# A change to a kernel

A Trainium2 kernel in raw Bass. Each change is traced through the code before it is run; then its result is given, and at the end why.

## The inputs

From the reference program:

~~~python
kernel_name = 'mk_xattn_ffn_d2_seqx_r8_7a8386'
~~~

The reference program's inputs, by name, type and shape:

~~~text
x: float32 [8, 128, 128]
ctx_768: float32 [8, 128, 96]
L0_xattn_Wq: float32 [128, 512]
L0_xattn_Wk: float32 [96, 512]
L0_xattn_Wv: float32 [96, 512]
L0_xattn_Wo: float32 [512, 128]
L0_xattn_bo: float32 [128]
L0_ffn_Wg: float32 [128, 8]
L0_ffn_W1: float32 [8, 128, 256]
L0_ffn_W2: float32 [8, 128, 256]
L0_ffn_W3: float32 [8, 256, 128]
L1_xattn_Wq: float32 [128, 128]
L1_xattn_bq: float32 [128]
L1_xattn_Wk: float32 [96, 128]
L1_xattn_bk: float32 [128]
L1_xattn_Wv: float32 [96, 128]
L1_xattn_bv: float32 [128]
L1_xattn_Wo: float32 [128, 128]
L1_xattn_bo: float32 [128]
L1_ffn_k0: bool [256, 512]
L1_ffn_k1: bool [512, 512]
L1_ffn_k2: bool [512, 128]
L1_ffn_s0: float32 []
L1_ffn_s1: float32 []
L1_ffn_s2: float32 []
~~~

## The kernel

This version passes the check below. Parts that the changes do not touch are left out, as marked.

~~~python
from contextlib import ExitStack
import concourse.bass as bass
from concourse import mybir
F32 = mybir.dt.float32
F32R = mybir.dt.float32r
I32 = mybir.dt.int32
U32 = mybir.dt.uint32
U8 = mybir.dt.uint8
ALU = mybir.AluOpType
ACT = mybir.ActivationFunctionType
X = mybir.AxisListType.X
P = 128
NB = 8
NP = NB // 2
TG = 512
NT = NB * P // TG
C = 128
CK = 96
CK1 = CK + 1
H0, D0 = 8, 64
I0 = H0 * D0
NC0 = I0 // P
E = 8
HID = 256
NH = HID // P
H1, D1 = 16, 8
NG = 4
NS = 4
VW = 32
F1, F2 = 512, 512
EPS = 1e-5
RSQRT_SEED = 0x5F3759DF
def f32(ap):
    return ap.bitcast(F32)
def program(nc, a, out):
    with ExitStack() as ctx:
        def sb(name, shape, dt=F32):
            return ctx.enter_context(nc.sbuf_tensor(name, shape, dt))
        def sem(name):
            return ctx.enter_context(nc.semaphore(name))
# ... lines 41 to 84 left out
        top = sb("top", [P, NB, 8])
# ... lines 86 to 115 left out
        k_st = sb("k_st", [P, NG, NB * P], F32R)
# ... lines 117 to 136 left out
        v_a = qo[:, :, :, :].rearrange("p z a (b h d) -> p (z a b) h d", h=H1, d=VW)
        q_all = h_c[:, :, :, :].rearrange("p s k n -> p (s k n)").rearrange("p (g n) -> p g n", g=NG)
        top_w = probs[:, :, :, :].rearrange("p s h k -> p s (h k)")[:, :, 0:TG].rearrange("p s (g m) -> p s g m", g=NG)
        q_sh = h_a[:, 0, 0:2, :]
        p1T = probsT[:, :, :, :].rearrange("p a (r g) q -> p a r g q", r=2)
        h_b = k_st[:, :, :].rearrange("p (s g) (u n) -> p s (g u) n", s=2, u=2)
        D_ORDER = ([(0, 0, m) for m in range(4)] + [(1, 0, 0), (1, 0, 1), (1, 0, 2), (0, 1, 0), (0, 1, 1), (0, 1, 2),
                    (0, 1, 3), (1, 0, 3)] + [(1, 1, m) for m in range(4)] + [(2, 0, 0), (2, 1, 0)])
        h_at = {(0, 0): h_a, (0, 1): h_b, (1, 0): h_c, (1, 1): h_a}
        yT = oT[:, :, :]
        fin = v_st[:, :, :]
        ps = ctx.enter_context(nc.psum_tensor("ps", [P, 8, 512], F32))
        D_POOL = (0, 2, 8)
        D_BANK = (1, 0, 2, 3, 4, 5)
        ND = len(D_BANK)
        def lo_count(n):
            return sum((m in D_POOL) == (n in D_POOL) for m in range(n + 1))
        M0 = 6
        NK1 = 2 * NP
        LN_BANK = ((M0, 5), (4, M0 + 1), (3, M0 + 1), (0, M0 + 1))
        S_BANK, E_BANK, W_BANK = 0, 2, 4
        def q_bank(n):
            return n if n < NG else 5 + 2 * (n % 2)
        def t_bank(b):
            return 5 if b < NB - 1 else M0
        def o_cols(b):
            return (W_BANK, 0) if b < NB - 1 else (M0, P)
        ld_x, ld_ctx, ld_v0, ld_w0, ld_w1, ld_d = (sem(n) for n in ("ld_x", "ld_ctx", "ld_v0", "ld_w0", "ld_w1", "ld_d"))
        ld_up = [sem("ld_up0"), sem("ld_up1")]
        ld_down = [sem("ld_down0"), sem("ld_down1")]
        stored = sem("stored")
        const_ok, zeros_ok, split_w0, split_w1, masks = (sem(n) for n in (
            "const_ok", "zeros_ok", "split_w0", "split_w1", "masks"))
        pool_step = sem("pool_step")
# ... lines 171 to 175 left out
        a_q_ps, a_qe, a_qo, a_s, a_max, a_exp, a_pt_ps, a_pt_v, a_pt_a, a_o, a_rs, a_norm, a_oT, a_wo, a_x = (
            sem("a_" + n) for n in ("q_ps", "qe", "qo", "s", "max", "exp", "pt_ps", "pt_v", "pt_a", "o", "rs", "norm",
                                    "oT", "wo", "x"))
        g_T, g_lT, g_ps, g_lg, g_top, g_idx, g_f, g_d, g_e, g_s, g_w, g_pick, g_sel, g_ok = (
            sem("g_" + n) for n in ("T", "lT", "ps", "lg", "top", "idx", "f", "d", "e", "s", "w", "pick", "sel", "ok"))
        b_hi, b_lo, b_h, b_g, b_silu, b_u, b_y, b_acc = (
            sem("b_" + n) for n in ("hi", "lo", "h", "g", "silu", "u", "y", "acc"))
        k1_ps, k1_part, k1_st, v1_ps, v1_ok = (sem(n) for n in ("k1_ps", "k1_part", "k1_st", "v1_ps", "v1_ok"))
        c_q_ps, c_part, c_q, c_v, c_s, c_max, c_w, c_qa, c_st, c_exp, c_o, c_ov, c_ovT, c_rs, c_norm, \
            c_oT_ps, c_oT, c_wo, c_x = (
                sem("c_" + n) for n in ("q_ps", "part", "q", "v", "s", "max", "w", "qa", "st", "exp", "o",
                                        "ov", "ovT", "rs", "norm", "oT_ps", "oT", "wo", "x"))
        d_w, d_ps, d_relu_a, d_relu_v, d_yT, d_hi, d_lo, d_lo_p, d_y, d_yT_ps, d_x = (
            sem("d_" + n) for n in ("w", "ps", "relu_a", "relu_v", "yT", "hi", "lo", "lo_p", "y", "yT_ps", "x"))
        A = a
        def stacked(ap):
            return ap[:, :].rearrange("c (h p d) -> c h p d", p=NS, d=D1)
        def repeated(ap):
            return ap[:, :].rearrange("c (h d) -> c h d", d=D1).unsqueeze(2).to_broadcast([ap.shape[0], H1, NS, D1])
        def row(ap, n):
            return ap.rearrange("(o c) -> o c", o=1).to_broadcast([n, ap.shape[0]])
        block = ctx.enter_context(nc.Block())
        @block.sync
        def _(sp):
# ... lines 200 to 217 left out
            def load_up(e, buf):
                sp.dma_start(w12[:, buf, 0:HID], A["L0_ffn_W1"][bass.ds(e, 1)].rearrange("o p h -> p (o h)")).then_inc(ld_up[buf], 16)
                sp.dma_start(w12[:, buf, HID:2 * HID], A["L0_ffn_W2"][bass.ds(e, 1)].rearrange("o p h -> p (o h)")).then_inc(ld_up[buf], 16)
            def load_down(e, buf):
                sp.dma_start(w3[:, buf, :, :], A["L0_ffn_W3"][bass.ds(e, 1)].rearrange("o (k p) c -> p (o k) c", p=P)).then_inc(ld_down[buf], 16)
# ... lines 223 to 232 left out
            for t in range(NT):
                sp.wait_ge(d_x, t + 1)
                sp.dma_start(out[t * 4:t * 4 + 4].rearrange("b t c -> t b c"),
                             fin[:, t, :].rearrange("p (b c) -> p b c", c=C)).then_inc(stored, 16)
            sp.wait_ge(stored, 16 * NT)
        @block.gpsimd
        def _(pool):
            step = [0]
            def chain(ins):
                step[0] += 1
                ins.then_inc(pool_step, 1)
                pool.wait_ge(pool_step, step[0])
            def ln_root(s, t):
                pool.wait_ge(ln_seed, s)
                bs = slice(4 * t, 4 * t + 4)
                v, y, h, z = ve[:, bs], rs[:, bs], nt[:, bs], nu[:, bs]
                chain(pool.tensor_tensor(h, y, y, ALU.mult))
                chain(pool.tensor_tensor(h, h, v, ALU.mult))
                chain(pool.tensor_scalar(z, h, -10.0 / 3, None, ALU.add))
                chain(pool.tensor_tensor(z, z, h, ALU.mult))
                chain(pool.tensor_scalar(z, z, 5.0, None, ALU.add))
                chain(pool.tensor_tensor(y, z, y, ALU.mult))
                chain(pool.tensor_tensor(h, y, y, ALU.mult))
                chain(pool.tensor_tensor(h, h, v, ALU.mult))
                chain(pool.tensor_scalar(h, h, -0.5 * 0.375 ** 3, 1.5 * 0.375, ALU.mult, ALU.add))
                pool.tensor_tensor(y, h, y, ALU.mult).then_inc(ln_rs, 1)
            def ln_scale(s, t):
                pool.wait_ge(ln_rs, s)
                for b in range(4 * t, 4 * t + 4):
                    pool.tensor_scalar(xn[:, b, :], x_sb[:, b, :], meanvar[:, b, 0:1], rs[:, b:b + 1],
                                       ALU.subtract, ALU.mult).then_inc(ln_xn, 1)
# ... lines 264 to 275 left out
            for w, hi, lo in ((wk0, wk0_hi, wk0_lo), (wq0, wq0_hi, wq0_lo)):
                rows = w.shape[0]
                chain(pool.tensor_copy(hi[0:rows, :], w))
                pool.tensor_tensor(lo[0:rows, :], w, f32(hi[0:rows, :]), ALU.subtract).then_inc(split_w0, 1)
            pool.wait_ge(ld_x, 16)
            for b in range(NB):
# ... lines 282 to 284 left out
            def split_repeated(w, hi, lo):
                chain(pool.tensor_copy(stacked(hi), repeated(w)))
                chain(pool.tensor_tensor(stacked(lo), repeated(w), stacked(f32(hi)), ALU.subtract))
                chain(pool.memset(stacked(f32(hi))[:, :, NS - 1, :], 0.0))
                pool.memset(stacked(f32(lo))[:, :, NS - 1, :], 0.0).then_inc(split_w1, 1)
            pool.wait_ge(k0_ps, NC0 * NT)
            split_repeated(wk1, wk1_hi, wk1_lo)
            pool.wait_ge(split_w1, 1)
# ... lines 293 to 295 left out
            def split_expert(e, buf):
                pool.wait_ge(ld_up[buf], (e - buf) * 16 + 32)
                if not isinstance(e, int) or e >= 2:
                    pool.wait_ge(b_g, e * 4 - 4)
                pool.tensor_tensor(w12_hi[:, buf, :], w12[:, buf, :], zero[:, :].to_broadcast([P, 2 * HID]),
                                   ALU.add).then_inc(b_hi, 1)
                pool.wait_ge(b_hi, e + 1)
                pool.tensor_tensor(w12_lo[:, buf, :], w12[:, buf, :], f32(w12_hi[:, buf, :]), ALU.subtract).then_inc(b_lo, 1)
# ... lines 304 to 309 left out
            split_repeated(wq1, wq1_hi, wq1_lo)
            ln_root(1, 0)
            pool.wait_ge(a_wo, NB)
            with pool.Fori(1, E // 2) as i:
# ... lines 314 to 316 left out
            chain(pool.memset(qo[:, :, :, :], 0.0))
            chain(pool.memset(v_a[:, :, :, D1:D1 + 1], 1.0))
            pool.wait_ge(v1_ok, NT)
            pool.tensor_copy(v_a[:, :, :, 0:D1], v1.rearrange("p b (h d) -> p b h d", d=D1)).then_inc(c_v, 1)
            for b in range(NB):
                if b == 4:
                    ln_root(2, 1)
                    pool.wait_ge(ln_rs, 2)
                    chain(pool.tensor_tensor(nm[:, 4:NB], meanvar[:, 4:NB, 0], rs[:, 4:NB], ALU.mult))
                    pool.tensor_scalar(nm[:, 4:NB], nm[:, 4:NB], -1.0, None, ALU.mult).then_inc(ln_nm, 1)
                pool.wait_ge(ln_xn, 2 * NB + b + 1)
                pool.tensor_tensor(x_sb[:, b, :], x_sb[:, b, :], bo1[:, :], ALU.add).then_inc(xb1, 1)
            ln_root(3, 0)
            ln_scale(3, 0)
            for n in D_POOL:
                layer, t, m = D_ORDER[n]
                pool.wait_ge(d_hi, n + 1)
                pool.wait_ge(d_relu_a, n // 2 + 1)
                h = h_at[layer, t]
                pool.tensor_tensor(h[:, 1, m, :], relu[:, n % ND, :], f32(h[:, 0, m, :]), ALU.subtract).then_inc(d_lo_p, 1)
        @block.tensor
        def _(pe):
            def keep_clock(n, bank):
                for _ in range(2 * n):
                    pe.matmul(ps[:, bank, 0:P], ones[:, 0:1].to_broadcast([P, P]), ones[:, :], start=True, stop=True)
            def split3(dst, w_hi, w_lo, x_hi, x_lo, start=True, stop=True):
                pe.matmul(dst, w_hi, x_hi, start=start, stop=False)
                pe.matmul(dst, w_hi, x_lo, start=False, stop=False)
                return pe.matmul(dst, w_lo, x_hi, start=False, stop=stop)
            def ln_transposes(s, t):
                for k in range(4):
                    pe.wait_ge(ln_xn, NB * s + 4 * t + k + 1)
                    ins = pe.transpose(ps[:, LN_BANK[s][t], k * P:(k + 1) * P], xn[:, 4 * t + k, :], ident[:, :])
                ins.then_inc(ln_ps, 1)
            pe.wait_ge(const_ok, 1)
            keep_clock(8, 7)
            pe.wait_ge(const_ok, 2)
            pe.wait_ge(ld_ctx, 16)
# ... lines 355 to 365 left out
            def k0_keys(t, k, bank):
                sl = slice(t * TG, (t + 1) * TG)
                split3(ps[:, bank, :], wk0_hi[0:CK, k * P:(k + 1) * P], wk0_lo[0:CK, k * P:(k + 1) * P],
                       ctxT_hi[0:CK, sl], ctxT_lo[0:CK, sl]).then_inc(k0_ps, 1)
# ... lines 370 to 379 left out
            def a_queries(p):
                for m in range(2):
                    for k in (2 * m, 2 * m + 1):
                        ins = split3(ps[:, M0 + m, (k % 2) * 2 * P:(k % 2 + 1) * 2 * P],
                                     wq0_hi[:, k * P:(k + 1) * P], wq0_lo[:, k * P:(k + 1) * P],
                                     xT_hi[:, bass.ds(p * 2 * P, 2 * P)], xT_lo[:, bass.ds(p * 2 * P, 2 * P)])
                    ins.then_inc(a_q_ps, 1)
            def a_scores(p, j):
                for h in range(H0):
                    if j == 0 and h % 4 == 0:
                        pe.wait_ge(a_qe if h == 0 else a_qo, p + 1)
                    rows, k = slice(h % 2 * D0, (h % 2 + 1) * D0), h // 2
                    b = p * 2 + j
                    ins = pe.matmul(ps[:, 2 * j + h % 2, k * P:(k + 1) * P], q0[rows, k, j * P:(j + 1) * P],
                                    kT0[rows, k, b * P:(b + 1) * P], start=True, stop=True)
                ins.then_inc(a_s, 1)
# ... lines 396 to 415 left out
            def a_out(p, j, last):
                bank = (M0 if last else 4) + j
                pe.wait_ge(a_oT, p * 2 + j + 1)
                for k in range(NC0):
                    ins = pe.matmul(ps[:, bank, 0:C], oT[:, j, k * P:(k + 1) * P], wo0[:, k, :],
                                    start=(k == 0), stop=(k == NC0 - 1))
                ins.then_inc(a_wo, 1)
# ... lines 423 to 451 left out
            a_queries(0)
            pe.wait_ge(ctxT_ok, NT)
            k0_keys(1, 0, 4)
            pe.wait_ge(k0_ok_a, 2)
            pe.wait_ge(k0_ok_v, 2)
            a_scores(0, 0)
            pe.wait_ge(ln_lo, NT)
            pe.wait_ge(ln_hi, NT)
            k0_keys(1, 1, 5)
            a_scores(0, 1)
# ... lines 462 to 467 left out
            def k1_keys(i, m):
                for k in range(2):
                    gs, cols = slice((2 * m + k) * P, (2 * m + k + 1) * P), bass.ds(i * 2 * P, 2 * P)
                    ins = split3(ps[:, M0 + m, k * 2 * P:(k + 1) * 2 * P], wk1_hi[:, gs], wk1_lo[:, gs],
                                 ctxT_hi[:, cols], ctxT_lo[:, cols])
                ins.then_inc(k1_ps, 1)
            pe.wait_ge(masks, 4)
            def gate_logits(t):
                split3(ps[0:E, 5 - t, :], wg_hi[:, :], wg_lo[:, :],
                       xT_hi[:, t * TG:(t + 1) * TG], xT_lo[:, t * TG:(t + 1) * TG]).then_inc(g_T, 1)
# ... lines 478 to 487 left out
            def b_down(q, slot, buf, i):
                pe.wait_ge(ld_down[buf], i * 16 + 16)
                pe.wait_ge(b_u, q * NH + NH)
                for k in range(4):
                    for c in range(NH):
                        ins = pe.matmul(ps[:, 4 + slot, k * C:(k + 1) * C], uT[:, slot, c, k * P:(k + 1) * P],
                                        w3[:, buf, c, :], start=(c == 0), stop=(c == NH - 1))
                ins.then_inc(b_y, 1)
            pe.wait_ge(ln_lo, 2 + 1)
            pe.wait_ge(b_lo, 1)
            pe.wait_ge(v1_ok, NT)
            b_hidden(0, 0, 0)
            gate_logits(0)
# ... lines 501 to 503 left out
            keep_clock(3, 4)
            pe.wait_ge(ln_lo, 2 * NT)
            gate_logits(1)
            b_hidden(1, 0, 1, (0,))
            pe.wait_ge(g_lT, NT)
            for b in range(NB):
                ins = pe.transpose(ps[:, 5, b * E:(b + 1) * E], lgT[:, b * P:(b + 1) * P], ident[0:E, 0:E])
            ins.then_inc(g_ps, 1)
            b_hidden(1, 0, 1, (1,))
            def b_pair(i, last):
# ... lines 514 to 523 left out
                if last:
                    pe.wait_ge(b_lo, E)
                    b_hidden(i * 4 + 5, 1, 0)
                else:
                    b_hidden(i * 4 + 5, 0, 1)
                k1_keys(i + 1, 0)
# ... lines 530 to 538 left out
            b_down(q + 3, 1, 1, NP - 1)
            keep_clock(3, M0 + 1)
            ln_transposes(2, 0)
            k1_keys(NP - 1, 1)
            keep_clock(4, M0)
            def c_queries(n):
                g, t = n % NG, n // NG
                bank = q_bank(n)
                pe.wait_ge(ln_lo, 2 * NT + t + 1)
                pe.wait_ge(ln_hi, 2 * NT + t + 1)
                if n >= NG + 2:
                    pe.wait_ge(c_q, n - 1)
                gs, sl = slice(g * P, (g + 1) * P), slice(t * TG, (t + 1) * TG)
                split3(ps[:, bank, :], wq1_hi[:, gs], wq1_lo[:, gs], xT_hi[:, sl], xT_lo[:, sl], stop=False)
                pe.matmul(ps[:, bank, :], bq1_s[:, gs], ones_r[:, :], start=False, stop=True).then_inc(c_q_ps, 1)
            def c_scores(b, a):
                if a == 0 and b in (0, 4):
                    pe.wait_ge(c_q, NG * (b // 4 + 1))
                if 2 * b + a > 0:
                    pe.wait_ge(c_max, 2 * b + a)
                for g in range(NG):
                    for r in (2 * a, 2 * a + 1):
                        rows, bs = slice(32 * r, 32 * r + 32), slice(b * P, (b + 1) * P)
                        ins = pe.matmul(ps[:, S_BANK + r % 2, g * P:(g + 1) * P], q_all[rows, g, bs], k_st[rows, g, bs],
                                        start=True, stop=True, tile_position=(32 * r, 0))
                ins.then_inc(c_s, 1)
            def c_shifted(b, a):
                if a == 0:
                    pe.wait_ge(c_qa, b + 1)
                if 2 * b + a > 0:
                    pe.wait_ge(c_exp, 2 * b + a)
                for g in range(NG):
                    for r in (2 * a, 2 * a + 1):
                        rows = slice(32 * r, 32 * r + 32)
                        ins = pe.matmul(ps[:, E_BANK + r % 2, g * P:(g + 1) * P], k_st[rows, g, b * P:(b + 1) * P],
                                        q_sh[rows, b % 2, g * P:(g + 1) * P], start=True, stop=True,
                                        tile_position=(32 * r, 0))
                ins.then_inc(c_st, 1)
            def c_turn_max(b):
                pe.wait_ge(c_max, 2 * b + 2)
                if b >= 1:
                    pe.wait_ge(c_qa, b)
                if b >= 4:
                    pe.wait_ge(c_x, b - 3)
                for g in range(NG):
                    ins = pe.transpose(ps[:, W_BANK, g * P:(g + 1) * P], top_w[:, b % 2, g, :], ident[:, :])
                ins.then_inc(c_w, 1)
            def c_values(b, a):
                pe.wait_ge(c_exp, 2 * b + a + 1)
                if a == 0:
                    if b == 0:
                        pe.wait_ge(c_v, 1)
                    elif b == 1:
                        pe.wait_ge(c_q, NG * NT)
                    else:
                        pe.wait_ge(c_ov, b - 1)
                for r in range(2):
                    for g in range(NG):
                        ins = pe.matmul(ps[VW * g:VW * (g + 1), M0 + b % 2, (2 * a + r) * P:(2 * a + r + 1) * P],
                                        v_a[:, b, 4 * g + 2 * a + r, :], p1T[:, a, r, g, :], start=True, stop=True)
                ins.then_inc(c_o, 1)
            def c_tail(b, stage):
                bank = t_bank(b)
                if stage == 0:
                    pe.wait_ge(c_ov, b + 1)
                    if b == 0:
                        pe.wait_ge(c_q, NG * NT - 1)
                    else:
                        pe.wait_ge(c_oT, b)
                    for r in range(4):
                        ins = pe.transpose(ps[:, bank, r * P:(r + 1) * P], ov[:, r * P:(r + 1) * P], ident[:, :])
                    ins.then_inc(c_ovT, 1)
                elif stage == 1:
                    pe.wait_ge(c_norm, b + 1)
                    pe.transpose(ps[:, bank, 0:P], o1[:, :], ident[:, :]).then_inc(c_oT_ps, 1)
                else:
                    pe.wait_ge(c_oT, b + 1)
                    if b + 3 < NB:
                        pe.wait_ge(c_qa, b + 4)
                    elif b < NB - 1:
                        pe.wait_ge(c_x, b)
                    ob, oc = o_cols(b)
                    pe.matmul(ps[:, ob, oc:oc + C], o1T[:, :], wo1[:, :], start=True, stop=True).then_inc(c_wo, 1)
            def d_unit(n):
                layer, t, m = D_ORDER[n]
                sl, ms = slice(t * TG, (t + 1) * TG), slice(m * P, (m + 1) * P)
                if n == 0:
                    pe.wait_ge(d_w, 3)
                if layer == 0:
                    pe.wait_ge(ln_lo, 3 * NT + t + 1)
                    pe.wait_ge(ln_hi, 3 * NT + t + 1)
                    terms = [(d0_w[:, ms], xx[:, sl]) for xx in (xT_hi, xT_lo)]
                else:
                    w = d1_w if layer == 1 else d2_w
                    h = h_at[layer - 1, t]
                    terms = [(w[:, k, ms], h[:, part, k, :]) for k in range(4) for part in range(2)]
                if n == 4:
                    pe.wait_ge(c_x, NB - 1)
                if n >= ND:
                    pe.wait_ge(d_relu_a if n % 2 == 0 else d_relu_v, (n - ND) // 2 + 1)
                for i, (w_, x_) in enumerate(terms):
                    if n == 6 and i == 4:
                        ln_transposes(3, 1)
                    if layer > 0 and i % 2 == 0:
                        made = D_ORDER.index((layer - 1, t, i // 2))
                        pe.wait_ge(d_lo_p if made in D_POOL else d_lo, lo_count(made))
                    ins = pe.matmul(ps[:, D_BANK[n % ND], :], w_, x_, start=(i == 0), stop=(i == len(terms) - 1))
                ins.then_inc(d_ps, 1)
            def c_step(s):
                if s < NB:
                    c_shifted(s, 0)
                if s + 2 < NB:
                    c_scores(s + 2, 0)
                if s == 0:
                    c_queries(NG + 2)
                if s + 1 < NB:
                    c_turn_max(s + 1)
                if s >= 2:
                    c_tail(s - 2, 1)
                if 1 <= s <= NB:
                    c_values(s - 1, 1)
                if s == NB:
                    d_unit(0)
                if s < NB:
                    c_shifted(s, 1)
                if s + 2 < NB:
                    c_scores(s + 2, 1)
                if s < NB:
                    c_values(s, 0)
                if s == 0:
                    c_queries(NG + 3)
                if 1 <= s <= NB:
                    c_tail(s - 1, 0)
                if s == NB - 1:
                    ln_transposes(3, 0)
                if s >= NB:
                    d_unit(2 * (s - NB) + 1)
                if s >= 2:
                    c_tail(s - 2, 2)
                if s == NB:
                    d_unit(2)
            pe.wait_ge(masks, 13)
            for n in range(NG):
                c_queries(n)
            pe.wait_ge(k1_st, NK1)
            c_scores(0, 0)
            keep_clock(3, M0)
            c_scores(0, 1)
            ln_transposes(2, 1)
            keep_clock(3, M0)
            c_turn_max(0)
            c_scores(1, 0)
            c_queries(NG)
            c_scores(1, 1)
            c_queries(NG + 1)
            for s in range(NB + 2):
                c_step(s)
            keep_clock(6, M0 + 1)
            for n in range(4, len(D_ORDER)):
                d_unit(n)
            for t in range(NT):
                pe.wait_ge(d_yT, t + 1)
                for k in range(4):
                    ins = pe.transpose(ps[:, M0 + t, k * P:(k + 1) * P], yT[:, t, k * P:(k + 1) * P], ident[:, :])
                ins.then_inc(d_yT_ps, 1)
        @block.scalar
        def _(act):
            def table(function):
                act.activation(warm[:, :], zero[:, :], function)
            def ln_hi_copy(s, t):
                act.wait_ge(ln_ps, NT * s + t + 1)
                sl = slice(t * TG, (t + 1) * TG)
                act.activation(xT_hi[:, sl], ps[:, LN_BANK[s][t], :], ACT.Copy).then_inc(ln_hi, 1)
            for t in range(NT):
                act.wait_ge(ctxT_ps, t + 1)
                act.activation(ctxT[0:CK, t * TG:(t + 1) * TG], ps[0:CK, t, :], ACT.Copy).then_inc(ctxT_f, 1)
            act.wait_ge(const_ok, 3)
            act.wait_ge(ctxT_f, NT)
            for b in range(NB):
                act.wait_ge(v0_ps, b + 1)
                act.activation(v0[:, b, :], ps[:, 4 + b % 2, :], ACT.Copy).then_inc(v0_ok, 1)
                if b < NT:
                    sl = slice(b * TG, (b + 1) * TG)
                    act.activation(ctxT_hi[:, sl], ctxT[:, sl], ACT.Copy).then_inc(ctxT_h, 1)
            ln_hi_copy(0, 0)
            for k in (0, 2):
                act.wait_ge(k0_ps, k + 1)
                act.activation(kT0[:, k, 0:TG], ps[:, k, :], ACT.Copy).then_inc(k0_ok_a, 1)
            ln_hi_copy(0, 1)
            def a_query_copy(n):
                act.wait_ge(a_q_ps, n + 2)
                act.activation(q0[:, 2:4, :], ps[:, M0 + 1, :].rearrange("p (k t) -> p k t", k=2), ACT.Copy,
                               scale=D0 ** -0.5).then_inc(a_qo, 1)
            def a_exp_heads(p, j):
                act.wait_ge(a_max, p * 2 + j + 1)
                for h in range(H0):
                    ins = act.activation(probs[:, j, h, :], ps[:, 2 * j + h % 2, (h // 2) * P:(h // 2 + 1) * P], ACT.Exp,
                                         bias=negmax[:, j, h:h + 1], scale=1.0, accum_out=sums[:, j, h:h + 1])
                ins.then_inc(a_exp, 1)
            def a_oT_copy(p, j):
                act.wait_ge(a_o, p * 2 + j + 1)
                act.activation(oT[:, j, :], ps[:, M0 + j, :], ACT.Copy).then_inc(a_oT, 1)
            def a_probsT_copy(p, j):
                act.wait_ge(a_pt_ps, p * 2 + j + 1)
                for m in range(j, 2):
                    act.activation(probsT[:, j, 4 * m:4 * m + 4, :].rearrange("p h k -> p (h k)"), ps[:, 4 + m, :],
                                   ACT.Copy).then_inc(a_pt_a, 1)
# ... lines 746 to 771 left out
            def b_silu_step(q):
                for c in range(NH):
                    v = q * NH + c
                    act.wait_ge(b_h, v + 1)
                    if not (isinstance(q, int) and q == 0):
                        act.wait_ge(b_u, v - 1)
                    act.activation(silu[:, c, :], ps[:, c, :], ACT.Silu).then_inc(b_silu, 1)
            def k1_signed(i, m):
                act.wait_ge(k1_ps, i * 2 + (m + 1))
                act.activation(part[:, m, :], ps[:, M0 + m, :], ACT.Copy, scale=sign[:, 1:2]).then_inc(k1_part, 1)
            def gate_copy(t):
                act.wait_ge(g_T, t + 1)
                act.activation(lgT[:, t * TG:(t + 1) * TG], ps[0:E, 5 - t, :], ACT.Copy).then_inc(g_lT, 1)
# ... lines 785 to 803 left out
            table(ACT.Exp)
            def c_query_signed(n):
                act.wait_ge(c_q_ps, n + 1)
                if n >= 2:
                    act.wait_ge(c_q, n - 1)
                else:
                    act.wait_ge(k1_st, NK1 - 1 + n)
                act.activation(part[:, n % 2, :], ps[:, q_bank(n), :], ACT.Copy,
                               scale=sign[:, 0:1]).then_inc(c_part, 1)
            ln_hi_copy(2, 0)
            k1_signed(NP - 1, 1)
            for n in range(NG):
                c_query_signed(n)
            def c_exp_half(b, a):
                act.wait_ge(c_st, 2 * b + a + 1)
                act.activation(p1T[:, a, :, :, :].rearrange("p r g q -> p r (g q)"), ps[:, E_BANK:E_BANK + 2, :], ACT.Exp,
                               scale=D1 ** -0.5).then_inc(c_exp, 1)
            def c_tail(b, stage):
                if stage == 0:
                    act.wait_ge(c_o, 2 * b + 2)
                    act.activation(ov[:, :], ps[:, M0 + b % 2, :], ACT.Copy).then_inc(c_ov, 1)
                else:
                    act.wait_ge(c_oT_ps, b + 1)
                    act.activation(o1T[:, :], ps[:, t_bank(b), 0:P], ACT.Copy).then_inc(c_oT, 1)
            def c_step(s):
                if s < NB:
                    c_exp_half(s, 0)
                if s == 0:
                    c_query_signed(NG + 2)
                if 1 <= s <= NB:
                    c_tail(s - 1, 0)
                if s == NB:
                    d_evacuate(0)
                if s >= 2:
                    c_tail(s - 2, 1)
                if s < NB:
                    c_exp_half(s, 1)
                if s == 0:
                    c_query_signed(NG + 3)
                if s == NB - 1:
                    ln_hi_copy(3, 0)
                if s == NB:
                    d_evacuate(1)
                    d_evacuate(2)
            def d_evacuate(n):
                layer, t, m = D_ORDER[n]
                act.wait_ge(d_ps, n + 1)
                if n == 0:
                    act.wait_ge(masks, 3)
                act.activation(h_at[layer, t][:, 0, m, :], ps[:, D_BANK[n % ND], :], ACT.Relu,
                               scale=scale2[:, layer:layer + 1]).then_inc(d_hi, 1)
                if n % 2 == 0:
                    if n >= ND + 4:
                        m = n - ND
                        act.wait_ge(d_lo_p if m in D_POOL else d_lo, lo_count(m))
                    act.activation(relu[:, n % ND, :], ps[:, D_BANK[n % ND], :], ACT.Relu,
                                   scale=scale2[:, layer:layer + 1]).then_inc(d_relu_a, 1)
            act.wait_ge(ln_nm, 1)
            for b in range(4, NB):
                act.activation(xn[:, b, :], x_sb[:, b, :], ACT.Identity, bias=nm[:, b:b + 1],
                               scale=rs[:, b:b + 1]).then_inc(ln_xn, 1)
            ln_hi_copy(2, 1)
            c_query_signed(NG)
            c_query_signed(NG + 1)
            for s in range(NB + 2):
                c_step(s)
            for n in range(3, 16):
                d_evacuate(n)
                if n == 5:
                    ln_hi_copy(3, 1)
            for t in range(NT):
                act.wait_ge(d_ps, 16 + t + 1)
                act.activation(yT[:, t, :], ps[:, D_BANK[(16 + t) % ND], :], ACT.Copy, scale=scale[:, 2:3]).then_inc(d_yT, 1)
        @block.vector
        def _(dve):
            nwt = [0]
            def ln_stats(b):
                dve.bn_stats(stats[:, b:b + 1, :].rearrange("p o s -> p (o s)") if isinstance(b, int) else
                             stats[:, bass.ds(b, 1), :].rearrange("p o s -> p (o s)"),
                             x_sb[:, b, :] if isinstance(b, int) else
                             x_sb[:, bass.ds(b, 1), :].rearrange("p o c -> p (o c)")).then_inc(ln_st, 1)
            def newton(ins):
                nwt[0] += 1
                ins.then_inc(ln_nw, 1)
                dve.wait_ge(ln_nw, nwt[0])
            def ln_moments(s, t):
                for b in range(4 * t, 4 * t + 4):
                    dve.wait_ge(ln_st, NB * s + b + 1)
                    dve.bn_aggr(meanvar[:, b, :], stats[:, b, :]).then_inc(ln_mv, 1)
            def ln_guess(s, t):
                bs = slice(4 * t, 4 * t + 4)
                ln_moments(s, t)
                dve.wait_ge(ln_mv, NB * s + 4 * t + 4)
                newton(dve.tensor_scalar(ve[:, bs], meanvar[:, bs, 1], EPS, None, ALU.add))
                newton(dve.tensor_scalar(nt[:, bs].bitcast(I32), ve[:, bs].bitcast(I32), 1, None, ALU.logical_shift_right))
                ins = dve.tensor_scalar(rs[:, bs].bitcast(I32), nt[:, bs].bitcast(I32), -1.0, float(RSQRT_SEED), ALU.mult, ALU.add)
                return ins
            def ln_seed_pool(s, t):
                ln_guess(s, t).then_inc(ln_seed, 1)
            def ln_root(s, t):
                bs = slice(4 * t, 4 * t + 4)
                newton(ln_guess(s, t))
                newton(dve.tensor_tensor(nt[:, bs], rs[:, bs], rs[:, bs], ALU.mult))
                newton(dve.tensor_tensor(nu[:, bs], nt[:, bs], ve[:, bs], ALU.mult))
                newton(dve.scalar_tensor_tensor(nt[:, bs], nu[:, bs], -10.0 / 3, nu[:, bs], ALU.add, ALU.mult))
                newton(dve.scalar_tensor_tensor(rs[:, bs], nt[:, bs], 5.0, rs[:, bs], ALU.add, ALU.mult))
                newton(dve.tensor_tensor(nt[:, bs], rs[:, bs], rs[:, bs], ALU.mult))
                newton(dve.scalar_tensor_tensor(nu[:, bs], nt[:, bs], -0.5 * 0.375 ** 3, ve[:, bs], ALU.mult, ALU.mult))
                newton(dve.scalar_tensor_tensor(rs[:, bs], nu[:, bs], 1.5 * 0.375, rs[:, bs], ALU.add, ALU.mult))
            def ln_scale(t):
                for b in range(4 * t, 4 * t + 4):
                    dve.tensor_scalar(xn[:, b, :], x_sb[:, b, :], meanvar[:, b, 0:1], rs[:, b:b + 1],
                                      ALU.subtract, ALU.mult).then_inc(ln_xn, 1)
            def ln_low(s, t):
                dve.wait_ge(ln_hi, NT * s + t + 1)
                sl = slice(t * TG, (t + 1) * TG)
                dve.tensor_tensor(xT_lo[:, sl], ps[:, LN_BANK[s][t], :], f32(xT_hi[:, sl]), ALU.subtract).then_inc(ln_lo, 1)
            dve.wait_ge(ld_x, 16)
            for b in range(NB):
                ln_stats(b)
            ln_root(0, 0)
            ln_scale(0)
            for t in range(NT):
                dve.wait_ge(ctxT_h, t + 1)
                sl = slice(t * TG, (t + 1) * TG)
                dve.tensor_tensor(ctxT_lo[:, sl], ctxT[:, sl], f32(ctxT_hi[:, sl]), ALU.subtract).then_inc(ctxT_ok, 1)
            ln_root(0, 1)
            ln_scale(1)
            def k0_copy(t, k, bank):
                dve.wait_ge(k0_ps, NC0 * t + k + 1)
                dve.tensor_copy(kT0[:, k, t * TG:(t + 1) * TG], ps[:, bank, :]).then_inc(k0_ok_v, 1)
            ln_low(0, 0)
            k0_copy(0, 1, 1)
            k0_copy(0, 3, 3)
# ... lines 938 to 966 left out
            def a_query_copy(n):
                dve.wait_ge(a_q_ps, n + 1)
                dve.tensor_scalar(q0[:, 0:2, :], ps[:, M0, :].rearrange("p (k t) -> p k t", k=2), D0 ** -0.5, None,
                                  ALU.mult).then_inc(a_qe, 1)
            def a_rowmax(p, j):
                dve.wait_ge(a_s, p * 2 + j + 1)
                dve.tensor_reduce(negmax[:, j, :].rearrange("p (h a) -> p a h", a=2),
                                  ps[:, 2 * j:2 * j + 2, :].rearrange("p a (h k) -> p a h k", k=P),
                                  X, ALU.max, negate=True).then_inc(a_max, 1)
            def a_probsT_copy(p):
                dve.wait_ge(a_pt_ps, p * 2 + 2)
                dve.tensor_copy(probsT[:, 1, 0:4, :].rearrange("p h k -> p (h k)"), ps[:, 4, :]).then_inc(a_pt_v, 1)
            def a_normalise(p, j):
                dve.wait_ge(a_exp, p * 2 + j + 1)
                dve.reciprocal(rsum[:, j, :], sums[:, j, :]).then_inc(a_rs, 1)
                dve.wait_ge(a_rs, p * 2 + j + 1)
                dve.tensor_tensor(probs[:, j, :, :], probs[:, j, :, :],
                                  rsum[:, j, :].unsqueeze(2).to_broadcast([P, H0, P]), ALU.mult).then_inc(a_norm, 1)
            def a_residual(p, j, last):
                dve.wait_ge(a_wo, p * 2 + j + 1)
                xs = x_sb[:, bass.ds(p * 2 + j, 1), :].rearrange("p o c -> p (o c)")
                dve.tensor_tensor(xs, ps[:, (M0 if last else 4) + j, 0:C], xs, ALU.add).then_inc(a_x, 1)
            def a_step(p, first, last):
                if not last:
# ... lines 991 to 1032 left out
            def b_gate(q, slot):
                for c in range(NH):
                    v = q * NH + c
                    dve.wait_ge(b_silu, v + 1)
                    dve.wait_ge(b_g, v + 1)
                    dve.tensor_tensor(uT[:, slot, c, :], ps[:, 2 + c, :], silu[:, c, :], ALU.mult).then_inc(b_u, 1)
            def b_add(q, slot, e, t, before):
                dve.wait_ge(b_y, q + 1)
                dve.wait_ge(b_acc, before)
                for k in range(4):
                    b = 4 * t + k
                    ins = dve.scalar_tensor_tensor(x_sb[:, b, :], ps[:, 4 + slot, k * C:(k + 1) * C],
                                                   comb[:, bass.ds(e, 1), b:b + 1].rearrange("p o b -> p (o b)"),
                                                   x_sb[:, b, :], ALU.mult, ALU.add)
                ins.then_inc(b_acc, 1)
            def k1_stack(i, m):
                dve.wait_ge(k1_part, i * 2 + (m + 1))
                dve.scalar_tensor_tensor(k_st[:, 2 * m:2 * m + 2, bass.ds(i * 2 * P, 2 * P)],
                                         ps[:, M0 + m, :].rearrange("p (g n) -> p g n", g=2), is_lo[:, 1:2],
                                         f32(part[:, m, :]).rearrange("p (g n) -> p g n", g=2),
                                         ALU.mult, ALU.add).then_inc(k1_st, 1)
# ... lines 1054 to 1058 left out
            for b in range(NB):
                dve.max(top[:, b, :], lg[:, b, :]).then_inc(g_top, 1)
            for b in range(NB):
                dve.wait_ge(g_top, b + 1)
                dve.max_index(topi[:, b, :], top[:, b, :], lg[:, b, :]).then_inc(g_idx, 1)
            dve.wait_ge(g_top, NB)
            dve.tensor_tensor(gd[:, :], top[:, :, 1], top[:, :, 0], ALU.subtract).then_inc(g_d, 1)
            dve.wait_ge(g_idx, NB)
            dve.tensor_copy(topf[:, :, :], topi[:, :, :]).then_inc(g_f, 1)
# ... lines 1068 to 1079 left out
            dve.wait_ge(g_sel, 2)
            for t in range(NT):
                bs = slice(4 * t, 4 * t + 4)
                dve.tensor_tensor(comb[:, :, bs].rearrange("p e b -> p b e"), picked[:, 0, bs, :], picked[:, 1, bs, :],
                                  ALU.add).then_inc(b_acc, 1)
            k1_stack(0, 0)
# ... lines 1086 to 1094 left out
                b_add(q + 3, 1, e + 1, 1, q + 4)
                b_gate(q + 5, 1)
                k1_stack(i + 1, 0)
            q = 2 * E - 4
            b_add(q, 0, E - 2, 0, q + 1)
            b_gate(q + 2, 0)
            b_add(q + 1, 1, E - 1, 0, q + 3)
            dve.wait_ge(b_acc, q + 4)
            for b in range(4):
                ln_stats(b)
            b_gate(q + 3, 1)
            ln_root(2, 0)
            b_add(q + 2, 0, E - 2, 1, q + 3)
            ln_scale(0)
            b_add(q + 3, 1, E - 1, 1, q + 5)
            ln_low(2, 0)
            k1_stack(NP - 1, 1)
            dve.wait_ge(b_acc, q + 6)
            for b in range(4, NB):
                ln_stats(b)
            def c_query_stack(n):
                g, t = n % NG, n // NG
                dve.wait_ge(c_part, n + 1)
                dve.scalar_tensor_tensor(q_all[:, g, t * TG:(t + 1) * TG], ps[:, q_bank(n), :],
                                         is_lo[:, 0:1], f32(part[:, n % 2, :]), ALU.mult, ALU.add).then_inc(c_q, 1)
            ln_seed_pool(2, 1)
            def c_top(b, a):
                dve.wait_ge(c_s, 2 * b + a + 1)
                top = top_w[:, b % 2, :, :].rearrange("p g (r m) -> p r g m", r=4)[:, 2 * a:2 * a + 2, :, 3 * D1]
                dve.tensor_reduce(top, ps[:, S_BANK:S_BANK + 2, :].rearrange("p r (g k) -> p r g k", g=NG), X, ALU.max,
                                  negate=True).then_inc(c_max, 1)
            def c_shift(b):
                dve.wait_ge(c_w, b + 1)
                dve.tensor_tensor(q_sh[:, b % 2, :].rearrange("p (g q) -> p g q", g=NG),
                                  ps[:, W_BANK, :].rearrange("p (g q) -> p g q", g=NG),
                                  f32(q_all[:, :, b * P:(b + 1) * P]), ALU.add).then_inc(c_qa, 1)
            def c_normalise(b):
                dve.wait_ge(c_ovT, b + 1)
                o = ps[:, t_bank(b), :].rearrange("p (r g d) -> p r g d", r=4, d=VW)
                rsum = rsum1[:, :].rearrange("p (r g) -> p r g", r=4)
                dve.reciprocal(rsum, o[:, :, :, D1]).then_inc(c_rs, 1)
                dve.wait_ge(c_rs, b + 1)
                if b >= 1:
                    dve.wait_ge(c_oT_ps, b)
                dve.tensor_tensor(o1[:, :].rearrange("p (g r d) -> p r g d", r=4, d=D1), o[:, :, :, 0:D1],
                                  rsum.unsqueeze(3).to_broadcast([P, 4, NG, D1]), ALU.mult).then_inc(c_norm, 1)
            def c_residual(b):
                dve.wait_ge(c_wo, b + 1)
                ob, oc = o_cols(b)
                dve.tensor_tensor(x_sb[:, b, :], ps[:, ob, oc:oc + C], x_sb[:, b, :], ALU.add).then_inc(c_x, 1)
                dve.wait_ge(c_x, b + 1)
                ln_stats(b)
            def c_step(s):
                if s + 2 < NB:
                    c_top(s + 2, 0)
                if s + 1 < NB:
                    c_shift(s + 1)
                if s == 0:
                    c_query_stack(NG + 2)
                if s + 2 < NB:
                    c_top(s + 2, 1)
                if s == 0:
                    c_query_stack(NG + 3)
                if 1 <= s <= NB:
                    c_normalise(s - 1)
                if s == 2:
                    dve.wait_ge(xb1, NB)
                if s >= 2:
                    c_residual(s - 2)
                if s == 5:
                    ln_seed_pool(3, 0)
                if s == NB - 1:
                    ln_low(3, 0)
                if s == NB:
                    d_whole(1)
                    d_low(1)
            def d_whole(n):
                dve.wait_ge(d_hi, n + 1)
                if n >= ND + 4:
                    dve.wait_ge(d_lo, lo_count(n - ND))
                layer = D_ORDER[n][0]
                dve.tensor_scalar(relu[:, n % ND, :], ps[:, D_BANK[n % ND], :], scale2[:, layer:layer + 1], 0.0,
                                  ALU.mult, ALU.max).then_inc(d_relu_v, 1)
            def d_low(n):
                layer, t, m = D_ORDER[n]
                h = h_at[layer, t]
                dve.wait_ge(d_hi, n + 1)
                dve.wait_ge(d_relu_a if n % 2 == 0 else d_relu_v, n // 2 + 1)
                dve.tensor_tensor(h[:, 1, m, :], relu[:, n % ND, :], f32(h[:, 0, m, :]), ALU.subtract).then_inc(d_lo, 1)
            for n in range(NG):
                c_query_stack(n)
            dve.wait_ge(zeros_ok, 1)
            c_top(0, 0)
            c_top(0, 1)
            ln_low(2, 1)
            c_shift(0)
            c_top(1, 0)
            c_query_stack(NG)
            c_top(1, 1)
            c_query_stack(NG + 1)
            for s in range(NB + 2):
                c_step(s)
            d_whole(3)
            d_low(3)
            ln_root(3, 1)
            ln_scale(1)
            for n in range(4, 16):
                if n % 2 == 1:
                    d_whole(n)
                if n == 5:
                    ln_low(3, 1)
                if n not in D_POOL:
                    d_low(n)
            for t in range(NT):
                dve.wait_ge(d_yT_ps, t + 1)
                dve.tensor_tensor(fin[:, t, :], ps[:, M0 + t, :],
                                  x_sb[:, 4 * t:4 * t + 4, :].rearrange("p b c -> p (b c)"), ALU.add).then_inc(d_x, 1)
_INS = ['x', 'ctx_768', 'L0_xattn_Wq', 'L0_xattn_Wk', 'L0_xattn_Wv', 'L0_xattn_Wo', 'L0_xattn_bo', 'L0_ffn_Wg',
# ... lines 1213 to 1215 left out
def kernel(**inputs):
# ... lines 1217 to 1222 left out
    for name in _INS:
# ... lines 1224 to 1228 left out
        args[name] = nc.dram_tensor(f"in_{name}", v.shape, _mybir.dt.from_np(v.dtype), kind="ExternalInput").ap()
    shape = inputs['x'].shape
    out = nc.dram_tensor("out_0", shape, _mybir.dt.float32, kind="ExternalOutput").ap()
# ... lines 1232 to 1235 left out
~~~

## The check

Each version is built for the chip and then run in the instruction-level simulator with its race detector on. The run must end, and the outputs must be finite and agree with the reference within bounds. A version can fail by a data race, a semaphore race, a deadlock, NaN or inf, wrong values, a read of memory that it has not written, or a refusal by the build. The simulator fills memory that was never written with NaN and refuses most reads of bytes that still belong to an earlier tile.

## Change 1, to the kernel above

~~~diff
--- before.py
+++ after.py
@@ -155,6 +155,8 @@
         NK1 = 2 * NP
         LN_BANK = ((M0, 5), (4, M0 + 1), (3, M0 + 1), (0, M0 + 1))
         S_BANK, E_BANK, W_BANK = 0, 2, 4
+        def s_bank(b, a):
+            return E_BANK if (b, a) == (0, 1) else S_BANK
         def q_bank(n):
             return n if n < NG else 5 + 2 * (n % 2)
         def t_bank(b):
@@ -326,8 +328,6 @@
                     pool.tensor_scalar(nm[:, 4:NB], nm[:, 4:NB], -1.0, None, ALU.mult).then_inc(ln_nm, 1)
                 pool.wait_ge(ln_xn, 2 * NB + b + 1)
                 pool.tensor_tensor(x_sb[:, b, :], x_sb[:, b, :], bo1[:, :], ALU.add).then_inc(xb1, 1)
-            ln_root(3, 0)
-            ln_scale(3, 0)
             for n in D_POOL:
                 layer, t, m = D_ORDER[n]
                 pool.wait_ge(d_hi, n + 1)
@@ -552,14 +552,16 @@
                 split3(ps[:, bank, :], wq1_hi[:, gs], wq1_lo[:, gs], xT_hi[:, sl], xT_lo[:, sl], stop=False)
                 pe.matmul(ps[:, bank, :], bq1_s[:, gs], ones_r[:, :], start=False, stop=True).then_inc(c_q_ps, 1)
             def c_scores(b, a):
-                if a == 0 and b in (0, 4):
-                    pe.wait_ge(c_q, NG * (b // 4 + 1))
-                if 2 * b + a > 0:
-                    pe.wait_ge(c_max, 2 * b + a)
+                if a == 0 and b == 4:
+                    pe.wait_ge(c_q, NG * NT)
+                if b > 0:
+                    pe.wait_ge(c_max, 1 if (b, a) == (1, 0) else 2 * b + a)
                 for g in range(NG):
+                    if b == 0 and a == 0 and g != 1:
+                        pe.wait_ge(c_q, max(g + 1, 2))
                     for r in (2 * a, 2 * a + 1):
                         rows, bs = slice(32 * r, 32 * r + 32), slice(b * P, (b + 1) * P)
-                        ins = pe.matmul(ps[:, S_BANK + r % 2, g * P:(g + 1) * P], q_all[rows, g, bs], k_st[rows, g, bs],
+                        ins = pe.matmul(ps[:, s_bank(b, a) + r % 2, g * P:(g + 1) * P], q_all[rows, g, bs], k_st[rows, g, bs],
                                         start=True, stop=True, tile_position=(32 * r, 0))
                 ins.then_inc(c_s, 1)
             def c_shifted(b, a):
@@ -647,50 +649,59 @@
             def c_step(s):
                 if s < NB:
                     c_shifted(s, 0)
+                if s == 0:
+                    c_queries(NG)
+                    c_shifted(s, 1)
+                    c_turn_max(s + 1)
+                    c_scores(s + 2, 0)
+                    c_values(s, 0)
+                    c_queries(NG + 1)
+                    c_scores(s + 2, 1)
+                    return
                 if s + 2 < NB:
                     c_scores(s + 2, 0)
-                if s == 0:
+                if s == 1:
                     c_queries(NG + 2)
                 if s + 1 < NB:
                     c_turn_max(s + 1)
                 if s >= 2:
                     c_tail(s - 2, 1)
-                if 1 <= s <= NB:
+                if s <= NB:
                     c_values(s - 1, 1)
+                if s == 1:
+                    c_queries(NG + 3)
+                if s == NB - 1:
+                    ln_transposes(3, 0)
                 if s == NB:
-                    d_unit(0)
+                    d_unit(1)
                 if s < NB:
                     c_shifted(s, 1)
                 if s + 2 < NB:
                     c_scores(s + 2, 1)
                 if s < NB:
                     c_values(s, 0)
-                if s == 0:
-                    c_queries(NG + 3)
-                if 1 <= s <= NB:
+                if s <= NB:
                     c_tail(s - 1, 0)
                 if s == NB - 1:
-                    ln_transposes(3, 0)
-                if s >= NB:
-                    d_unit(2 * (s - NB) + 1)
+                    d_unit(0)
                 if s >= 2:
                     c_tail(s - 2, 2)
-                if s == NB:
-                    d_unit(2)
+                if s >= NB:
+                    d_unit(s - NB + 2)
             pe.wait_ge(masks, 13)
             for n in range(NG):
                 c_queries(n)
             pe.wait_ge(k1_st, NK1)
+            keep_clock(6, M0)
             c_scores(0, 0)
-            keep_clock(3, M0)
             c_scores(0, 1)
+            keep_clock(2, M0)
+            c_scores(1, 0)
             ln_transposes(2, 1)
-            keep_clock(3, M0)
+            keep_clock(2, M0)
             c_turn_max(0)
-            c_scores(1, 0)
-            c_queries(NG)
+            keep_clock(1, M0)
             c_scores(1, 1)
-            c_queries(NG + 1)
             for s in range(NB + 2):
                 c_step(s)
             keep_clock(6, M0 + 1)
@@ -828,23 +839,20 @@
             def c_step(s):
                 if s < NB:
                     c_exp_half(s, 0)
-                if s == 0:
-                    c_query_signed(NG + 2)
+                if s <= 1:
+                    c_query_signed(NG + 2 * s)
                 if 1 <= s <= NB:
                     c_tail(s - 1, 0)
-                if s == NB:
-                    d_evacuate(0)
                 if s >= 2:
                     c_tail(s - 2, 1)
+                if s == NB - 1:
+                    ln_hi_copy(3, 0)
+                if s <= 1:
+                    c_query_signed(NG + 2 * s + 1)
                 if s < NB:
                     c_exp_half(s, 1)
-                if s == 0:
-                    c_query_signed(NG + 3)
-                if s == NB - 1:
-                    ln_hi_copy(3, 0)
-                if s == NB:
-                    d_evacuate(1)
-                    d_evacuate(2)
+                if s >= NB - 1:
+                    d_evacuate(s - NB + 1)
             def d_evacuate(n):
                 layer, t, m = D_ORDER[n]
                 act.wait_ge(d_ps, n + 1)
@@ -863,8 +871,6 @@
                 act.activation(xn[:, b, :], x_sb[:, b, :], ACT.Identity, bias=nm[:, b:b + 1],
                                scale=rs[:, b:b + 1]).then_inc(ln_xn, 1)
             ln_hi_copy(2, 1)
-            c_query_signed(NG)
-            c_query_signed(NG + 1)
             for s in range(NB + 2):
                 c_step(s)
             for n in range(3, 16):
@@ -901,8 +907,12 @@
             def ln_seed_pool(s, t):
                 ln_guess(s, t).then_inc(ln_seed, 1)
             def ln_root(s, t):
+                ln_seed_only(s, t)
+                ln_refine(t)
+            def ln_seed_only(s, t):
+                newton(ln_guess(s, t))
+            def ln_refine(t):
                 bs = slice(4 * t, 4 * t + 4)
-                newton(ln_guess(s, t))
                 newton(dve.tensor_tensor(nt[:, bs], rs[:, bs], rs[:, bs], ALU.mult))
                 newton(dve.tensor_tensor(nu[:, bs], nt[:, bs], ve[:, bs], ALU.mult))
                 newton(dve.scalar_tensor_tensor(nt[:, bs], nu[:, bs], -10.0 / 3, nu[:, bs], ALU.add, ALU.mult))
@@ -1104,10 +1114,10 @@
                 ln_stats(b)
             b_gate(q + 3, 1)
             ln_root(2, 0)
+            ln_scale(0)
             b_add(q + 2, 0, E - 2, 1, q + 3)
-            ln_scale(0)
+            ln_low(2, 0)
             b_add(q + 3, 1, E - 1, 1, q + 5)
-            ln_low(2, 0)
             k1_stack(NP - 1, 1)
             dve.wait_ge(b_acc, q + 6)
             for b in range(4, NB):
@@ -1121,7 +1131,7 @@
             def c_top(b, a):
                 dve.wait_ge(c_s, 2 * b + a + 1)
                 top = top_w[:, b % 2, :, :].rearrange("p g (r m) -> p r g m", r=4)[:, 2 * a:2 * a + 2, :, 3 * D1]
-                dve.tensor_reduce(top, ps[:, S_BANK:S_BANK + 2, :].rearrange("p r (g k) -> p r g k", g=NG), X, ALU.max,
+                dve.tensor_reduce(top, ps[:, s_bank(b, a):s_bank(b, a) + 2, :].rearrange("p r (g k) -> p r g k", g=NG), X, ALU.max,
                                   negate=True).then_inc(c_max, 1)
             def c_shift(b):
                 dve.wait_ge(c_w, b + 1)
@@ -1145,26 +1155,31 @@
                 dve.wait_ge(c_x, b + 1)
                 ln_stats(b)
             def c_step(s):
+                if s == 0:
+                    c_shift(1)
                 if s + 2 < NB:
                     c_top(s + 2, 0)
-                if s + 1 < NB:
+                if s == NB - 2:
+                    ln_seed_only(3, 0)
+                if s > 0 and s + 1 < NB:
                     c_shift(s + 1)
-                if s == 0:
-                    c_query_stack(NG + 2)
+                if s == NB - 2:
+                    ln_refine(0)
+                if s <= 1:
+                    c_query_stack(NG + 2 * s)
+                    c_query_stack(NG + 2 * s + 1)
                 if s + 2 < NB:
                     c_top(s + 2, 1)
-                if s == 0:
-                    c_query_stack(NG + 3)
                 if 1 <= s <= NB:
                     c_normalise(s - 1)
+                if s == NB - 2:
+                    ln_scale(0)
+                if s == NB - 1:
+                    ln_low(3, 0)
                 if s == 2:
                     dve.wait_ge(xb1, NB)
                 if s >= 2:
                     c_residual(s - 2)
-                if s == 5:
-                    ln_seed_pool(3, 0)
-                if s == NB - 1:
-                    ln_low(3, 0)
                 if s == NB:
                     d_whole(1)
                     d_low(1)
@@ -1186,12 +1201,10 @@
             dve.wait_ge(zeros_ok, 1)
             c_top(0, 0)
             c_top(0, 1)
+            c_top(1, 0)
+            c_shift(0)
             ln_low(2, 1)
-            c_shift(0)
-            c_top(1, 0)
-            c_query_stack(NG)
             c_top(1, 1)
-            c_query_stack(NG + 1)
             for s in range(NB + 2):
                 c_step(s)
             d_whole(3)
~~~

### Trace

1. Hunks in order.
 - New `s_bank(b, a)`: banks 2,3 for (0,1), otherwise 0,1.
 - Pool loses `ln_root(3, 0)` and `ln_scale(3, 0)` (ln_seed, ln_rs, ln_xn).
 - `c_scores`: waits on c_q split per g; the c_max wait for (1,0) becomes 1 and the one for (0,1) is dropped.
 - PE `c_step`: an s=0 path; queries 4..7 at s=0 and s=1; `ln_transposes(3, 0)` earlier; d_unit(0) at s=7, 1 and 2 at s=8, 3 at s=9.
 - PE prologue reordered, keep_clock counts changed (bank 6).
 - ACT `c_step`: signed copies 4,5 at s=0 and 6,7 at s=1; d_evacuate 0,1,2 at s=7,8,9.
 - DVE: `ln_root` split; tail of the expert phase reordered; `c_top` reads `s_bank`; LN(3,0) moves to s=6; stacks 4..7 move.

2. `c_scores(0,0)` with partial waits. Banks 0,1 last held `c_queries(0)` and `(1)`. g=0 waits `max(0+1, 2)` = 2, so both stacks have read those banks and q_all g=0,1 exist. g=2 waits 3 and g=3 waits 4. ACT's reads come before c_part, which comes before c_q. Each g is covered.

3. Does `c_scores(0,1)` overwrite unread query results in banks 2,3? It follows g=3's `c_q >= 4` on PE, so query_stack(2) and (3) have finished. LN (2,0) in bank 3 was consumed before `c_queries(3)` through `ln_lo >= 5`. Dropping c_max is covered because banks 0,1 are no longer its target.

4. `c_scores(1,0)` rewrites banks 0,1 after c_max >= 1, which is `c_top(0,0)`, their only reader. `c_scores(1,1)` waits 3; DVE order is top(0,0), top(0,1), top(1,0), so 3 means top(1,0) has read. `c_shifted(0,0)` rewrites banks 2,3: it waits `c_qa >= 1`, c_shift(0) needs `c_w >= 1`, and `c_turn_max(0)` needs `c_max >= 2`, meaning top(0,1). The Trainium skill warns that TensorE writes from different row tiles into one bank need synchronisation; rows 64/96 in banks 2,3 and then rows 0/32 have this chain between them, and banks 0,1 have the c_max waits.

5. Prologue deadlock. PE: scores(0,0), (0,1), (1,0), ln_transposes(2,1), turn_max(0), scores(1,1). DVE: top, top, top(1,0) (c_s 3), shift(0), ln_low(2,1), top(1,1). ln_transposes(2,1) needs ln_xn 21..24 from ACT after signed copies 0..3, with ln_nm from Pool's `ln_root(2, 1)`, seeded as ln_seed 2 before DVE's stacks. No loop. The keep_clocks target bank 6, whose last reader precedes `k1_st >= NK1`; the first one now follows that wait.

6. s=0. PE: shifted(0,0), query 4 (bank 5), shifted(0,1) (c_exp 1), turn_max(1) (c_max 4, c_qa 1), scores(2,0), values(0,0) (bank 6), query 5 (bank 7), scores(2,1) (c_max 5). Bank 7 held LN (2,1); both queries wait `ln_lo >= 6`. ACT: exp(0,0), signed 4, signed 5, exp(0,1). Signed 5 needs query 5, which needs only c_exp 1 and c_v before it. DVE: shift(1) (c_w 2), top(2,0), stacks 4,5, top(2,1). All supplied.

7. s=1. shifted(1,0) waits c_exp 2, scores(3,0) waits c_max 6, query 6 waits c_q 5 (bank 5 read by stack 4), query 7 waits c_q 6 (bank 7). ACT's signed 6 waits c_q 5 and signed 7 waits 6, guarding part. `c_values(1,0)` into bank 7 waits c_q 8; `c_tail(0,0)` into bank 5 waits c_q 7. ACT's tail(0,0) sits between signed 6 and 7 and needs c_o 2, supplied by values(0,1), which precedes query 7. DVE's shift(2) needs turn_max(2), which is ahead of query 7. It drains. `c_scores(4,0)` then waits 8.

8. Reused SBUF. p1T half 1: exp(s,1) follows shifted(s,1), issued after values(s-1,1); TensorE matmuls complete in program order by the Trainium skill. top_w buffer 0 is rewritten by top(2,0), after scores(2,0), after turn_max(0). q_sh buffer 0 is rewritten by shift(2), after turn_max(2), after shifted(0,1).

9. LN(3,0) on DVE. Residuals 0..3 are issued at s=2..5, so `ln_st >= 28` can be met at s=6. newton waits order each root step, and ln_scale(0) follows ln_refine(0), raising ln_xn from 24 to 28. Could ACT's stage-2 increments mix with these? Pool waits ln_xn 24 before its last xb1, and DVE waits `xb1 >= 8` at s=2, so they are finished. The same wait orders Pool's use of nt, nu and rs[4:8] before ln_root(3,1). No consumer of a third ln_seed or ln_rs remains in the printed lines.

10. `ln_transposes(3, 0)` at s=7 writes bank 0. turn_max(7) already waited c_max 16, so all tops are read. It waits ln_xn 28 from DVE s=6, which needs turn_max(7) and `c_tail(5, 0)`, both at PE s=6. ACT's ln_hi_copy precedes exp(7,1), and PE's transposes precede shifted(7,1). DVE's ln_low follows c_normalise(6), which needs `c_tail(6, 0)`; that needs ACT's tail(6,0) and (5,1), issued earlier. d_unit(0) waits `ln_lo >= 7` after c_tail(6,0) on PE. No cycle.

11. d_unit(0) uses bank 1, free after c_max 16. d_unit(1) uses bank 0, read by ln_low under ln_lo 7. d_unit(2) uses bank 2 at s=8, after values(7,1) waited c_exp 16; d_unit(3) likewise uses bank 3.

12. Does early d_evacuate(0) destroy live q_sh? It writes `h_a[:, 0, 0, :]`, which is q_sh buffer 0, while batch 7 uses `7 % 2` = 1. Batch 6 finished by c_st 14, which ACT waited for. d_evacuate(1) writes buffer 1 at s=8, after exp(7,1) waited c_st 16. Pool's part-1 write lies outside q_sh. relu's allocation is in omitted lines, so an alias there cannot be judged.

13. s=8 and 9: ACT evac(1) follows c_tail(6,1), and d_unit(1) precedes c_tail(7,0) on PE. DVE's d_whole(1) waits d_hi 2, then residual(7) needs c_wo 8 from s=9; evac(2) needs d_ps 3 from PE s=8. Each d_unit runs once.

14. Expert tail. ln_scale(0) needs only x_sb[0:4], final at b_acc q+4. Could ln_low(2,0) ahead of b_add(q+3) hang? PE's ln_transposes(2,0) follows b_down(q+3), whose printed waits are ld_down and b_u, met by b_gate(q+3); b_add(q+2) precedes ln_low, freeing slot 0. b_pair is partly left out. Bank 3 was read by that gate. b_acc order is unchanged.

15. No fault is found. The riskiest new access is ACT's d_evacuate(0) over q_sh buffer 0 while batch 7 is live, closed by `q_sh[rows, b % 2, ...]` selecting buffer 1. Next is the E-bank use by `c_scores(0,1)`, closed by the c_max/c_qa chain. A pass is forecast, with relu's hidden placement the remaining doubt.

Verdict before the run: it passes the check (chance of passing: 85 in 100).

### Result

The version passed the check. It also gave the right result on a Trainium2 chip.

## Why change 1 passed

A near version failed with a data race:

~~~text
PsumBankConflict: PSUM bank conflict (core 0): PE WRITE(ps) and the earlier Activation READ(ps) both use PSUM bank 1, partitions 0-31, and nothing orders them: the earlier instruction is Activation instruction #158 and engine PE is only synchronized with Activation instructions through #157.
Prior Instruction I-2337 : ACT Activation wait:S[k1_st]>=8 out=[dt.float32r@part_set+512:[[1024, 128], [1, 512]]] in=[dt.float32@ps_set+512:[[4096, 128], [1, 512]], 0, dt.float32@sign_set:[[3, 128], [1, 1]], 0] func=ActivationFunctionType.Copy  update:S[c_part]++1
[cut]
~~~

From that version to this one:

~~~diff
--- before.py
+++ after.py
@@ -558,6 +558,6 @@
                     pe.wait_ge(c_max, 1 if (b, a) == (1, 0) else 2 * b + a)
                 for g in range(NG):
-                    if b == 0 and a == 0:
-                        pe.wait_ge(c_q, g + 1)
+                    if b == 0 and a == 0 and g != 1:
+                        pe.wait_ge(c_q, max(g + 1, 2))
                     for r in (2 * a, 2 * a + 1):
                         rows, bs = slice(32 * r, 32 * r + 32), slice(b * P, (b + 1) * P)
~~~

The easiest place to break is the first score write, now admitted before all four query stacks finish. In `c_scores(0, 0)` g selects only columns, `g * P:(g + 1) * P`; r selects the bank through `s_bank(b, a) + r % 2`. So g=0 already writes both banks 0 and 1, where `c_queries(0)` and `c_queries(1)` left their results.

The near version's `pe.wait_ge(c_q, g + 1)` waited only for 1 at g=0, so only query 0 was known to be consumed. Its message shows the other read: I-2337 reads `ps_set+512` (bank 1), writes `part_set+512` and waits `S[k1_st]>=8`, which matches `c_query_signed(1)`. PE is synchronised only through Activation #157, likely `c_query_signed(0)`. PE's own `k1_st` wait, also 8, does not order it after that copy. The PE instruction is cut off; likely it is the g=0, r=1 matmul.

`max(g + 1, 2)` makes g=0 wait for `c_query_stack(1)`, which waits for `c_part` 2 and so for that copy; g=1 needs nothing more. The kernel before the change waited `NG * (b // 4 + 1)`, 4. The rule, one bank and quadrant with two unordered engines, comes from the message and the Trainium skill's PSUM page.

The trace in hindsight. Step 2 decided it: g=0 waits 2, so both stacks have read banks 0 and 1.

Step 6, "needs only c_exp 1 and c_v before it", is false: `c_turn_max(1)`, issued before query 5, also waits c_max 4 and c_qa 1, and query 5 itself waits ln_lo and ln_hi 6. Step 14, "needs only x_sb[0:4]", is false: `ln_scale` also reads `meanvar` and `rs`. Step 15, "while batch 7 is live", is false for q_sh: ACT's exp(7,1) waits c_st 16 before `d_evacuate(0)`, so every shifted matmul is done.

Step 12 left relu's unseen allocation open, and step 14 rested on the partly omitted b_pair; the pass shows no fault from either in that run.

To carry over. When one wait is split into per-group waits, check which index selects the PSUM bank: the first group must wait for the readers of every bank it writes, not only for the data of its own group.
